# A change to a kernel

A Trainium2 kernel in raw Bass. Each change is traced through the code before it is run; then its result is given, and at the end why.

## The inputs

From the reference program:

~~~python
kernel_name = 'mk_gnn_preln_d1_gnn_r64_00b106'
_drawn_inputs = setup_inputs
def setup_inputs(seed: int=0):
    np.random.seed(seed)
    _w = jnp.asarray
    def _rec_inputs():
        import jax
        import jax.numpy as jnp
        _gk = jax.random.key(seed)
        x = -0.0003713 + 1 * jax.random.normal(jax.random.fold_in(_gk, 1), (100000, 128), jnp.float32)
        src = jax.random.randint(jax.random.fold_in(_gk, 2), (25000,), 0, 100000, jnp.int32)
        dst = jnp.minimum((100000 * jax.random.uniform(jax.random.fold_in(_gk, 3), (25000,)) ** 2.0).astype(jnp.int32), 99999)
        _o = jnp.argsort(dst, stable=True)
        src = src[_o]
        dst = dst[_o]
        return (x, src, dst)
    x, src, dst = _rec_inputs()
    def _L0_gnn_setup():
        import jax, jax.numpy as jnp
        import numpy as np
        N = 100000
        E = 15625
        D_IN = 128
        D_OUT = 128
        key = jax.random.key(seed)
        ks = jax.random.split(key, 6)
        ego_embedding = jax.random.normal(ks[0], (N, D_IN), dtype=jnp.float32)
        norm = jax.random.uniform(ks[1], (N, 1), dtype=jnp.float32)
        src = jax.random.randint(ks[2], (E,), 0, N, dtype=jnp.int32)
        dst = jax.random.randint(ks[3], (E,), 0, N, dtype=jnp.int32)
        s = 1.0 / np.sqrt(D_IN)
        W1 = jax.random.uniform(ks[4], (D_IN, D_OUT), dtype=jnp.float32, minval=-s, maxval=s)
        W2 = jax.random.uniform(ks[5], (D_IN, D_OUT), dtype=jnp.float32, minval=-s, maxval=s)
        return {'ego_embedding': ego_embedding, 'norm': norm, 'src': src, 'dst': dst, 'W1': W1, 'W2': W2}
    _L0_gnn_all = _L0_gnn_setup()
    _L0_gnn_in = {k: v for k, v in _L0_gnn_all.items() if k in ('W1', 'W2')}
    del _L0_gnn_all
    return {'x': x, 'src': src, 'dst': dst, 'L0_gnn_W1': _L0_gnn_in['W1'], 'L0_gnn_W2': _L0_gnn_in['W2']}
def setup_inputs(seed=0):
    import zlib
    import numpy as np
    out = dict(_drawn_inputs(seed))
    spreads = {}
    factors = {'L0_gnn_W2': 3.703}
    for name, (base, spread) in spreads.items():
        noise = np.random.default_rng([zlib.crc32(name.encode()), seed]).standard_normal(out[name].shape)
        drawn = base * np.exp(spread * noise) if base else spread * noise
        out[name] = jnp.asarray(drawn.astype(out[name].dtype))
    for name, factor in factors.items():
        out[name] = (out[name] * factor).astype(out[name].dtype)
    return out
~~~

## The kernel

This version passes the check below. Parts that the changes do not touch are left out, as marked.

~~~python
from contextlib import ExitStack
import numpy as np
import concourse.bass as bass
from concourse import mybir
ALU = mybir.AluOpType
ACT = mybir.ActivationFunctionType
AX = mybir.AxisListType
F32 = mybir.dt.float32
F16 = mybir.dt.float16
BF16 = mybir.dt.bfloat16
I32 = mybir.dt.int32
P = 128
D = 128
# ... lines 14 to 16 left out
TD = 16
TE = 4
TS = TD + 2 * TE
NQ = TD // 4
BUFS = 4
XBUFS = 12
UN = 12
class Step:
    def __init__(self, blk, r):
        self.blk, self.r = blk, r
    def __call__(self, d=0):
        return self.blk * UN + (self.r + d)
    def buf(self, d=0, n=BUFS):
        return (self.r + d) % n
    def dma(self, d=0, per=1, n=BUFS):
        return (self.blk * (UN // n) + ((self.r + d) // n + 1)) * (16 * per)
def gnn_preln_kernel(nc, x, src, dst, W1, W2, out):
    N = x.shape[0]
    E = src.shape[0]
    CH = P * TD
    STEPS = -(-N // CH)
    G = STEPS * TE
    assert G * P >= E and D == x.shape[1]
    LASTP = (N - (STEPS - 1) * CH) // TD
    assert (STEPS - 1) * CH + LASTP * TD == N
    Q = G // 2
    QW = 2 * P
# ... lines 44 to 61 stand in the diff
    CW = 4 * P
    padded = nc.dram_tensor("padded_edges", [2, GP], I32).ap()
    sdst = nc.dram_tensor("sorted_dst", [GP + 2, 1], I32).ap()
    ssrc = nc.dram_tensor("sorted_src", [GP + 2, 1], I32).ap()
    flagd = nc.dram_tensor("late_flag", [1, 1], I32).ap()
    lated = nc.dram_tensor("edge_rows", [Q * P, 2 * D], F32).ap()
    with ExitStack() as ctx:
        def sb(name, shape, dt=F32):
            return ctx.enter_context(nc.sbuf_tensor(name, shape, dt))
        def sem(name):
            return ctx.enter_context(nc.semaphore(name))
        def sems(name, n=BUFS):
            return [sem(f"{name}{i}") for i in range(n)]
        ident = sb("ident", [P, P])
# ... lines 76 to 80 left out
        xin = sb("xin", [P, BUFS, TD * D])
        ybuf = sb("ybuf", [P, BUFS, TD * D])
        xo = sb("xo", [P, 2, TD * D])
# ... lines 84 to 90 stand in the diff
        hdt = sb("hdt", [P, 2, TE * P])
        agg = sb("agg", [P, 2, TE * P])
        prod = sb("prod", [P, 2, TE * P])
        msg = sb("msg", [P, 2, TE * D])
        ye = sb("ye", [P, BUFS, TE * D])
        oe = sb("oe", [P, BUFS, TE, D])
        bst = sb("bst", [P, 2, TS * 3])
        mean = bst[:, :, 1::3]
        m2 = bst[:, :, 2::3]
        guard = sb("guard", [P, BUFS, TD + TE])
# ... lines 101 to 126 stand in the diff
        urow = sb("urow", [1, Q])
        umax = sb("umax", [1, 1])
        ufli = sb("ufli", [1, 1], I32)
        lrow = sb("lrow", [P, 2, 2 * D])
# ... lines 131 to 143 stand in the diff
        crowi = crow.bitcast(I32)
        place = xin[:, 2, CW:CW + 1].bitcast(I32)
        placek = xin[:, 2, CW + 1:CW + 5]
        tie = xin[:, 2, CW + 5:CW + 9]
        guardi = xin[0:1, 2, CW + 9:CW + 10].bitcast(I32)
        thr, dcf, cacc, rank = (xin[:, 2, 3 * P * 2 + k * G:3 * P * 2 + (k + 1) * G] for k in range(4))
        ecol = xin[:, 3, 0:3 * G].bitcast(I32).rearrange("p (g c) -> p g c", c=3)
        estage = xin[:, 3, 3 * G:3 * G + 6].bitcast(I32).rearrange("p (b c) -> p b c", b=2)
        pt = ctx.enter_context(nc.psum_tensor("pt", [P, 2, 512], F32))
        pu = ctx.enter_context(nc.psum_tensor("pu", [P, 2, 512], F32))
        pe_s = ctx.enter_context(nc.psum_tensor("pe_s", [P, 512], F32))
        pe_d = ctx.enter_context(nc.psum_tensor("pe_d", [P, 512], F32))
        pe_m = ctx.enter_context(nc.psum_tensor("pe_m", [P, 512], F32))
        pe_x = ctx.enter_context(nc.psum_tensor("pe_x", [P, 512], F32))
        turned = [pt[:, 0, :], pt[:, 1, :], pu[:, 0, :], pu[:, 1, :], pe_s[:], pe_d[:], pe_m[:], pe_x[:]]
# ... lines 159 to 173 left out
        s_totalrow = sem("s_totalrow")
        s_totals = sem("s_totals")
# ... lines 176 to 192 stand in the diff
        s_urow = sem("s_urow")
        s_uflag = sem("s_uflag")
# ... lines 195 to 205 left out
        u_back = sem("u_back")
        x_loaded = sems("x_loaded")
        x_loaded2 = sems("x_loaded2_")
# ... lines 209 to 215 stand in the diff
        staged = sem("staged")
        sstaged = sem("sstaged")
        bn_done = sem("bn_done")
        sd_ready = sem("sd_ready")
        rs_chain = sem("rs_chain")
# ... lines 221 to 235 left out
        d2_ready = sem("d2_ready")
        dd_ready = sem("dd_ready")
        rd_ready = sem("rd_ready")
        f_done = sem("f_done")
        late_got = sems("late_got", 2)
# ... lines 241 to 250 left out
        def has(i, d):
            return i is None or 0 <= i + d < STEPS
# ... lines 253 to 258 left out
        def _(sp):
            sp.dma_start(w1[:], W1).then_inc(s_w, 16)
            sp.dma_start(w2[:], W2).then_inc(s_w, 16)
            sp.wait_ge(s_filled, 1)
            flat = lambda t, a, b, q: t[a:b].rearrange("(q w) -> q w", q=q)
            sp.dma_start(nat[0:QF, 0, :], flat(dst, 0, QF * QW, QF)).then_inc(s_nat, 16)
            sp.dma_start(nat[QF:Q, 0, 0:QR], flat(dst, QF * QW, E, 1)).then_inc(s_nat, 16)
            sp.dma_start(nat[0:1, 1, 1:QW], flat(dst, 0, QW - 1, 1)).then_inc(s_nat, 16)
            sp.dma_start(nat[1:QF, 1, :], flat(dst, QW - 1, QF * QW - 1, QF - 1)).then_inc(s_nat, 16)
            sp.dma_start(nat[QF:Q, 1, 0:QR + 1], flat(dst, QF * QW - 1, E, 1)).then_inc(s_nat, 16)
            sp.dma_start(nat[0:QF, 2, :], flat(dst, 1, QF * QW + 1, QF)).then_inc(s_nat, 16)
# ... lines 270 to 291 stand in the diff
                    src_rows, np_ = chunk(x, s, i, 0)
                    for half, loaded in enumerate((x_loaded, x_loaded2)):
                        f = slice(half * TD * D // 2, (half + 1) * TD * D // 2)
                        sp.dma_start(xin[0:np_, s.buf(), f], src_rows[:, f]).then_inc(loaded[s.buf()], 16)
                    sp.dma_start(
# ... lines 297 to 302 stand in the diff
                    sp.dma_start(dst_rows, xo[0:np_, s.buf(-4, 2), :]).then_inc(out_stored[s.buf(-4)], 16)
                    sp.dma_start(lated[bass.ds(s(-4) * (2 * P), 2 * P), :].rearrange("(h p) w -> p h w", h=2),
                                 oe[:, s.buf(-4), :, :].rearrange("p (h t) f -> p h (t f)", h=2)
                                 ).then_inc(late_stored[s.buf(-4)], 16)
            steps(sp, do, STEPS + 3)
            for b in range(BUFS):
                n = len(range(b, STEPS, BUFS))
                sp.wait_ge(out_stored[b], 16 * n)
                sp.wait_ge(late_stored[b], 16 * n)
# ... lines 312 to 318 stand in the diff
                               pattern=[[-1, P]], channel_multiplier=1).then_inc(s_ident, 1)
            pool.wait_ge(s_uflag, 1)
            unsorted = pool.value_load(ufli[:], min_val=0, max_val=1)
            with pool.If(unsorted > 0):
                pool.wait_ge(u_begin, 1)
                for a, row in enumerate((0, 3)):
                    pool.dma_start(padded[a].rearrange("(q w) -> q w", q=Q), nat[:, row, :]).then_inc(u_pad, 16)
# ... lines 326 to 336 left out
                for at in (0, GP + 1):
                    pool.dma_start(sdst[at:at + 1, :], guardi).then_inc(u_guard, 16)
                def load_chunk(c):
                    pool.dma_start(crowi, padded[0, bass.ds(c * CW, CW)].rearrange("(o w) -> o w", o=1)
                                   .to_broadcast([P, CW])).then_inc(u_row, 16)
# ... lines 342 to 362 left out
                put_group(0, 0, first=True)
                with pool.Fori(0, G // 2 - 1) as half:
                    put_group(half * 2 + 1, 1)
                    put_group(half * 2 + 2, 0)
                put_group(G - 1, 1, last=True)
                pool.wait_ge(u_put, 32 * G)
                pool.wait_ge(u_guard, 32)
# ... lines 370 to 378 stand in the diff
                                        bounds_check=limit, oob_is_err=False).then_inc(done, 16)
            def scatter(rows, index, done):
                pool.indirect_dma_start(out=out, out_offset=bass.IndirectOffsetOnAxis(ap=index, axis=0),
                                        in_=rows, in_offset=None,
# ... lines 383 to 393 stand in the diff
                if has(i, d - XBUFS):
                    pool.wait_ge(relu_done, s(d - XBUFS + 1))
                    pool.wait_ge(f_done, s(d - XBUFS + 1))
                after = d - XBUFS + 1
                if has(i, after):
# ... lines 399 to 405 stand in the diff
                for k in range(TE):
# ... lines 407 to 426 stand in the diff
                if has(i, -3):
                    b = s.buf(-3)
                    pool.wait_ge(f_done, s(-2))
                    pool.wait_ge(out_stored[b], s.dma(-3))
                    if has(i, -4):
                        pool.wait_ge(out_stored[s.buf(-4)], s.dma(-4))
                    if has(i, -6):
                        pool.wait_ge(scattered[s.buf(-6)], s.dma(-6, TE))
# ... lines 435 to 447 left out
            with pool.If(late > 0):
                def bring(q, b):
                    pool.tensor_copy(lstage[:, b, :], idl[:, bass.ds(q, 1), :].rearrange("p o h -> p (o h)")
                                     ).then_inc(lstaged, 1)
                    pool.dma_start(lrow[:, b, :], lated[bass.ds(q * P, P), :]).then_inc(late_got[b], 16)
# ... lines 453 to 470 left out
        def _(dve):
            link = [0]
            def chain(ins):
# ... lines 474 to 490 stand in the diff
            dve.tensor_scalar(nident[:], ident[:], -1.0, None, ALU.mult).then_inc(s_const, 1)
            dve.wait_ge(s_nat, 16 * 9)
# ... lines 493 to 508 stand in the diff
                dve.tensor_tensor(nl, nat[:, 0, :], nat[:, 2, :], ALU.is_equal)
                dve.tensor_copy(nf16[:], nf)
                chain(dve.tensor_tensor_scan(cloc, nf, onesq, 0.0, ALU.mult, ALU.add))
                dve.tensor_copy(endc[:, 0:1], cloc[:, QW - 1:QW])
                dve.tensor_copy(endc[:, 2:3], nf[:, 0:1])
                dve.scalar_tensor_tensor(endc[:, 1:2], cloc[:, QW - 1:QW], float(QW), nf[:, 0:1],
                                         ALU.is_equal, ALU.mult)
# ... lines 516 to 531 left out
            with dve.If(unsorted > 0):
                ulink = [0]
                def uchain(ins, after=0):
                    ulink[0] += 1
                    ins.then_inc(u_ch, 1)
                    dve.wait_ge(u_ch, ulink[0] + after)
# ... lines 538 to 551 left out
                with dve.Fori(0, GP // CW) as c:
# ... lines 553 to 556 left out
                    dve.tensor_copy(thr[:, bass.ds(c * 4, 4)], dcf[:, bass.ds(c * 4, 4)]).then_inc(u_ch, 1)
                    with dve.Fori(0, G) as g:
                        dve.wait_ge(u_ch, c * each + g + (before + 1))
                        dve.tensor_scalar(cjunk, crowf, thr[:, bass.ds(g, 1)], None, ALU.is_lt, ALU.add,
                                          accum_out=cacc[:, bass.ds(g, 1)]).then_inc(u_ch, 1)
                    for k in range(4):
                        dve.wait_ge(u_ch, c * each + (before + 1 + G + k))
                        dve.scalar_tensor_tensor(cjunk, crowf, dcf[:, bass.ds(c * 4 + k, 1)], masks[:, k, :],
                                                 ALU.is_equal, ALU.mult, accum_out=tie[:, k:k + 1]).then_inc(u_ch, 1)
                    dve.wait_ge(u_ch, c * each + (before + 1 + G + 4))
                    dve.tensor_tensor(rank, rank, cacc, ALU.add).then_inc(u_ch, 1)
                    dve.wait_ge(u_ch, c * each + (before + 2 + G + 4))
                    dve.tensor_tensor(rank[:, bass.ds(c * 4, 4)], rank[:, bass.ds(c * 4, 4)], tie, ALU.add
                                      ).then_inc(u_ch, 1)
# ... lines 571 to 577 stand in the diff
            for k in range(3):
                dve.tensor_copy(rows[0:1, k, 0:Q], pe_s[0:1, k * P:k * P + Q])
            chain(dve.tensor_reduce(rows[0:1, 5, 0:1], pe_s[0:1, 3 * P:3 * P + Q], AX.X, ALU.max))
            dve.tensor_copy(fli[:], rows[0:1, 5, 0:1]).then_inc(s_late, 1)
            chain(dve.tensor_tensor_scan(rows[0:1, 3, 0:Q], rows[0:1, 1, 0:Q], rows[0:1, 0, 0:Q], 0.0,
                                         ALU.mult, ALU.add))
            dve.tensor_tensor(rows[0:1, 4, 1:Q], rows[0:1, 2, 1:Q], rows[0:1, 3, 0:Q - 1], ALU.mult).then_inc(s_carryrow, 1)
# ... lines 585 to 591 left out
            dve.tensor_scalar(endc[:, 6:7], cloc[:, 0:1], 0.0, None, ALU.is_equal).then_inc(s_firstc, 1)
            chain(dve.tensor_scalar(fsm, cloc, 0.0, None, ALU.is_equal))
            dve.wait_ge(s_firsts, 1)
            for k in range(2):
                last = dve.tensor_copy(rows[0:1, 6 + k, 0:Q], pe_s[0:1, k * P:k * P + Q])
            chain(last)
            dve.tensor_tensor_scan(rows[0:1, 8, Q - 1::-1], rows[0:1, 7, Q - 1::-1], rows[0:1, 6, Q - 1::-1], 0.0,
                                   ALU.mult, ALU.add).then_inc(s_totalrow, 1)
            dve.wait_ge(s_totals, 1)
            chain(dve.tensor_copy(flr[:], pe_d[0:Q, 0:1]))
            dve.scalar_tensor_tensor(natf[:, 7, :], fsm, flr[:, 0:1], cloc, ALU.mult, ALU.add
# ... lines 603 to 641 stand in the diff
                b = s.buf(d)
                dve.wait_ge(x_loaded[b], s.dma(d))
                for t in range(0, TD, 2):
                    if t == TD // 2:
                        dve.wait_ge(x_loaded2[b], s.dma(d))
                    row_pair(s, d, t, xin[:, b, t * D:(t + 2) * D].rearrange("p (r f) -> p f r", r=2))
            def stats_edges(s, d):
                e = s.buf(d, XBUFS)
                dve.wait_ge(xs_got[e], s.dma(d, TE, XBUFS))
                for t in range(0, TE, 2):
                    row_pair(s, d, TD + t, xs[:, e, t:t + 2, :].rearrange("p r f -> p f r"))
                dve.wait_ge(xd_got[e], s.dma(d, TE, XBUFS))
# ... lines 654 to 672 left out
            for piece in (stats_dense, stats_edges, stats_guard):
                piece(Step(0, 0), 0)
            def do(s, i):
                if has(i, -1):
                    b, h, hp = s.buf(-1), s.buf(-1, 2), s.buf(-2, 2)
                    dve.wait_ge(et_done, s())
                    dve.wait_ge(same_loaded[b], s.dma(-1))
                    if has(i, -3):
# ... lines 681 to 687 stand in the diff
                    dve.tensor_tensor_scan(agg[:, h, :], same[:, b, :], pe_s[:], start, ALU.mult, ALU.add
                                           ).then_inc(scan_done, 1)
                if has(i, 0):
                    e, h = s.buf(0, XBUFS), s.buf(0, 2)
                    dve.wait_ge(sd_ready, s(1))
# ... lines 693 to 734 stand in the diff
                    out_edges(s, 0, TE)
# ... lines 736 to 741 stand in the diff
                    dve.scalar_tensor_tensor(ye[:, s.buf(-1), :], mb, SLOPE, mb, ALU.mult, ALU.max
                                             ).then_inc(ye_done, 1)
# ... lines 744 to 766 stand in the diff
                    if q >= 2 or has(i, -1):
                        act.wait_ge(m_done, s() * NQ + (q - 1))
                    act.activation(ct[:, q % 2, :], pt[:, q % 2, :], ACT.Relu).then_inc(t_evac, 1)
                def copy_quarter(q):
                    act.wait_ge(m_done, s() * NQ + (q + 1))
                    act.copy(ybuf[:, s.buf(), q * 512:(q + 1) * 512], pu[:, q % 2, :]).then_inc(u_evac, 1)
                def relu_rows(to, rows, scale, bias):
                    for t in range(TE):
                        last = act.activation(to[:, t, :], rows[:, t, :], ACT.Relu, bias=bias[:, t:t + 1],
                                              scale=scale[:, t:t + 1])
                    return last
                def squares(first, last):
                    b = s.buf(-1)
                    for t in range(first, last):
                        act.activation(junk[:, t, :], ybuf[:, b, t * D:(t + 1) * D], ACT.Square,
                                       accum_out=ss[:, b, t:t + 1])
                if has(i, 0):
# ... lines 784 to 786 left out
                    act.activation(sd[:], m2[:, s.buf(0, 2), TD:TS], ACT.Sqrt, scale=1.0 / D, bias=eps[:, 0:1]
                                   ).then_inc(sd_ready, 1)
                if has(i, -1):
                    act.wait_ge(et_done, s())
# ... lines 791 to 798 stand in the diff
                    relu_quarter(1)
                    if has(i, -4):
                        act.wait_ge(f_done, s(-3))
                    copy_quarter(0)
                if has(i, -2):
                    b = s.buf(-2)
                    act.wait_ge(ye_done, s(-1))
                    for t in range(TE):
                        last = act.activation(junk[:, TD + t, :], ye[:, b, t * D:(t + 1) * D], ACT.Square,
                                              accum_out=ss[:, b, TD + t:TD + t + 1])
                    last.then_inc(ss_done, 1)
                if has(i, 0):
                    e, h = s.buf(0, XBUFS), s.buf(0, 2)
                    act.wait_ge(affine_ready, s(1))
                    if has(i, -2):
                        act.wait_ge(et_done, s(-1))
# ... lines 815 to 825 stand in the diff
                    copy_quarter(2)
                if has(i, -1):
# ... lines 828 to 839 left out
        def _(pe):
# ... lines 841 to 846 left out
            pe.matmul(pe_d[0:Q, 0:1], rows[0:1, 4, 0:Q], ones[0:1, 0:1], start=True, stop=True).then_inc(s_carry, 1)
            pe.wait_ge(s_firstc, 1)
            for k in range(2):
                last = pe.matmul(pe_s[0:1, k * P:k * P + Q], endc[:, 5 + k:6 + k], ident[0:Q, 0:Q], start=True, stop=True)
            last.then_inc(s_firsts, 1)
# ... lines 852 to 879 stand in the diff
                        pe.wait_ge(t_evac, s() * NQ + (q - 1))
                    for t in range(4):
                        f = slice(t * D, (t + 1) * D)
                        col = q * 4 + t
                        pe.matmul(pt[:, q % 2, f], xin[:, s.buf(), col * D:(col + 1) * D], ident[:],
# ... lines 885 to 888 left out
                def mul_quarter(q):
# ... lines 890 to 892 left out
                    for t in range(4):
                        f = slice(t * D, (t + 1) * D)
                        last = pe.matmul(pu[:, q % 2, f], ct[:, q % 2, f], w1[:], start=True, stop=True)
                    last.then_inc(m_done, 1)
                if has(i, 0):
                    pe.wait_ge(bn_done, s(1))
# ... lines 899 to 904 stand in the diff
                if has(i, -1):
                    h = s.buf(-1, 2)
# ... lines 907 to 910 left out
                    for t in range(TE):
                        f = slice(t * D, (t + 1) * D)
                        pe.matmul(pe_m[:, f], hdt[:, h, f], w1[:], start=True, stop=False)
# ... lines 914 to 919 stand in the diff
                    h = s.buf(0, 2)
# ... lines 921 to 943 left out
~~~

## The check

Each version is built for the chip and then run in the instruction-level simulator with its race detector on. The run must end, and the outputs must be finite and agree with the reference within bounds. A version can fail by a data race, a semaphore race, a deadlock, NaN or inf, wrong values, a read of memory that it has not written, or a refusal by the build. The simulator fills memory that was never written with NaN and refuses most reads of bytes that still belong to an earlier tile.

## Change 1, to the kernel above

~~~diff
--- before.py
+++ after.py
@@ -44,18 +44,17 @@
     QF = E // QW
     QR = E - QF * QW
     assert QF == Q - 1 and 0 < QR < QW
-    LO = 2 * P
-    J = -(-N // LO)
-    HU = 12
-    assert (G - BUFS) % HU == 0
-    TURNS = (G - BUFS) // HU
+    RW = G
+    RL = E - (P - 1) * RW
+    assert 0 < RL <= RW and 2 * RW + TE <= 512
+    BEYOND = 1 << 17
+    assert N < BEYOND
     PAD = float(1 << 20)
     EARLY = XBUFS - 3
     SKIPS = (4, 8)
     AHEAD = EARLY - len(SKIPS)
-    NORMS = 3
     LOOPS = (STEPS - 1 - AHEAD) // UN
-    ntab = nc.dram_tensor("norm_table", [LO * J, 1], F32).ap()
+    srcd = nc.dram_tensor("src_rows", [Q, QW], F32).ap()
     nfd = nc.dram_tensor("same_segment", [Q, QW], BF16).ap()
     unsortd = nc.dram_tensor("unsorted_rows", [Q, 1], F32).ap()
     GP = G * P
@@ -84,7 +83,15 @@
         ct = sb("ct", [P, 2, 4 * D])
         xs = sb("xs", [P, XBUFS, TE, D])
         xd = sb("xd", [P, XBUFS, TE, D])
-        nsrc = sb("nsrc", [P, XBUFS, TE])
+        srow = sb("srow", [P, BUFS, TE * P])
+        ge = sb("ge", [P, 2, 2, TE * P], F16)
+        first = sb("first", [P, 1])
+        ftab = sb("ftab", [P, 2, RW], F16)
+        fcar = sb("fcar", [P, 1], F16)
+        fcarf = sb("fcarf", [P, 1])
+        s4 = sb("s4", [P, Q, 2])
+        cnt = sb("cnt", [P, TE])
+        deg = sb("deg", [P, TE])
         same = sb("same", [P, BUFS, TE * P], BF16)
         hs = sb("hs", [P, 2, TE, D])
         hd = sb("hd", [P, 2, TE, D])
@@ -101,26 +108,23 @@
         sd = sb("sd", [P, 2 * TE])
         rs = sb("rs", [P, 2, 2 * TE])
         scs = sb("scs", [P, 2, TE])
-        norms = sb("norms", [P, TE])
         bia = sb("bia", [P, 2, 2 * TE])
         ss = sb("ss", [P, BUFS, TD + TE])
-        d2 = sb("d2", [P, TD + TE])
-        dd = sb("dd", [P, TD + TE])
-        rd = sb("rd", [P, TD + TE])
+        d2 = sb("d2", [P, TD + 2 * TE])
+        dd = sb("dd", [P, TD + 2 * TE])
+        rd = sb("rd", [P, TD + 2 * TE])
         junk = sb("junk", [P, TD + TE, D], BF16)
-        idx = sb("idx", [P, STEPS, 4, 2, 2], I32)
+        cjk = sb("cjk", [P, RW], BF16)
+        idx = sb("idx", [P, STEPS, 3, 2, 2], I32)
         idl = sb("idl", [P, Q, 2], I32)
-        lohi = sb("lohi", [P, 2, Q, 2])
         nd = sb("nd", [P, Q, 2])
-        stage = sb("stage", [P, XBUFS, 3 * TE], I32)
+        stage = sb("stage", [P, XBUFS, 2 * TE], I32)
         sstage = sb("sstage", [P, BUFS, TE], I32)
         lstage = sb("lstage", [P, 2, 2], I32)
         nf16 = sb("nf16", [Q, QW], BF16)
-        iotaf = sb("iotaf", [P, J], F16)
         rowi = sb("rowi", [Q, 2], I32)
         lim = sb("lim", [Q, 1])
         endc = sb("endc", [Q, 7])
-        rows = sb("rows", [1, 9, P])
         flr = sb("flr", [Q, 1])
         fli = sb("fli", [1, 1], I32)
         ucol = sb("ucol", [Q, 1])
@@ -131,13 +135,10 @@
         nat = xo[0:Q, 1, 0:5 * QW].bitcast(I32).rearrange("q (a w) -> q a w", a=5)
         natf = xo[0:Q, 0, :].rearrange("q (a w) -> q a w", a=8)
         df, nf, nl, cloc, fsm, flf, onesq, ioq = (ye[0:Q, k // 2, k % 2 * QW:(k % 2 + 1) * QW] for k in range(8))
-        iotai = oe[:, 0, :, :].rearrange("p t f -> p (t f)")[:, 0:J].bitcast(I32)
-        ohl = ybuf[:, 0, 0:BUFS * LO // 2].bitcast(F16).rearrange("p (b j) -> p b j", b=BUFS)
-        ohh = ybuf[:, 1, 0:BUFS * J // 2].bitcast(F16).rearrange("p (b j) -> p b j", b=BUFS)
-        ohd = ybuf[:, 2, 0:LO].bitcast(F16)[:, 0:J]
-        tabs = hdt[:].rearrange("p b f -> p (b f)")[:, 0:2 * J]
-        tabq = agg[:].rearrange("p b f -> p (b f)")[:, 0:2 * J]
-        ndq = prod[:, 0, 0:2 * Q]
+        rows = ybuf[0:1, 0, 0:9 * P].rearrange("o (r p) -> o r p", r=9)
+        iotai = oe[:, 0, :, :].rearrange("p t f -> p (t f)")[:, 0:QW].bitcast(I32)
+        fdp = xo[:, 1, 5 * QW:5 * QW + 2 * RW].bitcast(I32).rearrange("p (a w) -> p a w", a=2)
+        fdd = xo[:, 1, 5 * QW + 2 * RW:5 * QW + 3 * RW].bitcast(I32)
         masks = xin[:, 0, :].rearrange("p (k w) -> p k w", k=4)
         crow, crowf, cjunk, cio = (xin[:, 1, k * CW:(k + 1) * CW] for k in range(4))
         cioi = xin[:, 2, 0:CW].bitcast(I32)
@@ -176,17 +177,9 @@
         s_natf = sem("s_natf")
         s_turn = sem("s_turn")
         s_idx = sem("s_idx")
-        s_cnt = sem("s_cnt")
-        s_ndq = sem("s_ndq")
-        s_oh = sem("s_oh")
-        s_ohd = sem("s_ohd")
-        s_oha = sem("s_oha")
-        s_ohu = sem("s_ohu")
-        s_tab = sem("s_tab")
-        s_tabq = sem("s_tabq")
-        s_tabr = sem("s_tabr")
-        s_ntab = sem("s_ntab")
         s_nfd = sem("s_nfd")
+        s_fd = sem("s_fd")
+        s_ftab = sem("s_ftab")
         s_flag = sem("s_flag")
         s_unsorted = sem("s_unsorted")
         s_udram = sem("s_udram")
@@ -209,7 +202,11 @@
         same_loaded = sems("same_loaded")
         xs_got = sems("xs_got", XBUFS)
         xd_got = sems("xd_got", XBUFS)
-        nsrc_got = sems("nsrc_got", XBUFS)
+        srow_loaded = sems("srow_loaded")
+        ge_done = sem("ge_done")
+        lk_done = sem("lk_done")
+        cnt_done = sem("cnt_done")
+        dg_chain = sem("dg_chain")
         out_stored = sems("out_stored")
         late_stored = sems("late_stored")
         scattered = sems("scattered")
@@ -270,22 +267,30 @@
             sp.dma_start(nat[QF:Q, 2, 0:QR - 1], flat(dst, QF * QW + 1, E, 1)).then_inc(s_nat, 16)
             sp.dma_start(nat[0:QF, 3, :], flat(src, 0, QF * QW, QF)).then_inc(s_nat, 16)
             sp.dma_start(nat[QF:Q, 3, 0:QR], flat(src, QF * QW, E, 1)).then_inc(s_nat, 16)
+            for a, at in ((0, 0), (1, 1)):
+                for lo, hi in ((0, 112), (112, P - 1)):
+                    sp.dma_start(fdp[at + lo:at + hi, a, :], flat(dst, lo * RW, hi * RW, hi - lo)).then_inc(s_fd, 16)
+            sp.dma_start(fdp[P - 1:P, 0, 0:RL], flat(dst, (P - 1) * RW, E, 1)).then_inc(s_fd, 16)
             sp.wait_ge(s_unsorted, 1)
             sp.dma_start(unsortd, ucol[:]).then_inc(s_udram, 16)
             sp.wait_ge(s_udram, 16)
             sp.dma_start(urow[:], unsortd.rearrange("q o -> o q")).then_inc(s_urow, 16)
             sp.wait_ge(s_natf, 1)
             sp.dma_start(nfd, nf16[:]).then_inc(s_nfd, 16)
+            sp.dma_start(srcd, natf[:, 0, :]).then_inc(s_nfd, 16)
             sp.wait_ge(s_late, 1)
             sp.dma_start(flagd, fli[:]).then_inc(s_flag, 16)
-            sp.wait_ge(s_nfd, 16)
+            sp.wait_ge(s_nfd, 32)
             same_flat = nfd.rearrange("q w -> (q w)")
+            src_flat = srcd.rearrange("q w -> (q w)")
+            def load_srow(s, d):
+                sp.dma_start(
+                    srow[:, s.buf(d), :],
+                    src_flat[bass.ds(s(d) * (TE * P), TE * P)].rearrange("(o w) -> o w", o=1).to_broadcast([P, TE * P]),
+                ).then_inc(srow_loaded[s.buf(d)], 16)
+            for i in range(3):
+                load_srow(Step(0, 0), i)
             def do(s, i):
-                if i == BUFS:
-                    sp.wait_ge(s_tabr, 1)
-                    for h in range(2):
-                        sp.dma_start(ntab[h * P * J:(h + 1) * P * J, :].rearrange("(p j) o -> p (j o)", p=P),
-                                     tabs[:, h * J:(h + 1) * J]).then_inc(s_ntab, 16)
                 if has(i, 0):
                     if has(i, -4):
                         sp.wait_ge(f_done, s(-3))
@@ -297,6 +302,10 @@
                         same[:, s.buf(), :],
                         same_flat[bass.ds(s() * (TE * P), TE * P)].rearrange("(o w) -> o w", o=1).to_broadcast([P, TE * P]),
                     ).then_inc(same_loaded[s.buf()], 16)
+                if has(i, 3):
+                    if has(i, -1):
+                        sp.wait_ge(ge_done, s())
+                    load_srow(s, 3)
                 if has(i, -4):
                     sp.wait_ge(f_done, s(-3))
                     dst_rows, np_ = chunk(out, s, i, -4)
@@ -312,7 +321,7 @@
         @block.gpsimd
         def _(pool):
             pool.memset(ident[:], 0.0).then_inc(s_zero, 1)
-            pool.iota(iotai, pattern=[[1, J]], base=0, channel_multiplier=0)
+            pool.iota(iotai, pattern=[[1, QW]], base=0, channel_multiplier=0)
             pool.iota(rowi[:, 0:1], pattern=[[0, 1]], base=0, channel_multiplier=1).then_inc(s_iota, 1)
             pool.wait_ge(s_zero, 1)
             pool.affine_select(out=ident[:], in_=ident[:], compare_op=ALU.not_equal, fill=1.0, base=0,
@@ -370,9 +379,12 @@
                 for row, (rows_of, at) in enumerate(((sdst, 1), (sdst, 0), (sdst, 2), (ssrc, 1))):
                     pool.dma_start(nat[:, row, :], rows_of[at:at + GP, :].rearrange("(q w) o -> q (w o)", q=Q)
                                    ).then_inc(u_back, 16)
+                pool.wait_ge(s_fd, 16 * 5)
+                for a in range(2):
+                    pool.dma_start(fdp[a:P, a, :], sdst[1:1 + (P - a) * RW, :].rearrange("(q w) o -> q (w o)", w=RW)
+                                   ).then_inc(u_back, 16)
             pool.wait_ge(s_idx, 1)
             row_limit = pool.to_reg(N - 1)
-            tab_limit = pool.to_reg(LO * J - 1)
             def gather(to, rows, index, limit, done):
                 pool.indirect_dma_start(out=to, out_offset=None, in_=rows,
                                         in_offset=bass.IndirectOffsetOnAxis(ap=index, axis=0),
@@ -383,11 +395,11 @@
                                         bounds_check=row_limit, oob_is_err=False).then_inc(done, 16)
             def stage_gather(s, d):
                 pool.tensor_copy(stage[:, s.buf(d, XBUFS), :],
-                                 idx[:, bass.ds(s(d), 1), 0:3, :, :].rearrange("p o a q h -> p (o a q h)")
+                                 idx[:, bass.ds(s(d), 1), 0:2, :, :].rearrange("p o a q h -> p (o a q h)")
                                  ).then_inc(staged, 1)
             def stage_scatter(s, d):
                 pool.tensor_copy(sstage[:, s.buf(d), :],
-                                 idx[:, bass.ds(s(d), 1), 3:4, :, :].rearrange("p o a q h -> p (o a q h)")
+                                 idx[:, bass.ds(s(d), 1), 2:3, :, :].rearrange("p o a q h -> p (o a q h)")
                                  ).then_inc(sstaged, 1)
             def gather_rows(s, i, d):
                 b = s.buf(d, XBUFS)
@@ -399,7 +411,6 @@
                     used = s.buf(after, XBUFS)
                     pool.wait_ge(xs_got[used], s.dma(after, TE, XBUFS))
                     pool.wait_ge(xd_got[used], s.dma(after, TE, XBUFS))
-                    pool.wait_ge(nsrc_got[used], s.dma(after, TE, XBUFS))
                 pool.wait_ge(staged, s(d + 1))
                 if has(i, d + 1):
                     stage_gather(s, d + 1)
@@ -407,20 +418,11 @@
                     gather(xs[:, b, k, :], x, stage[:, b, k:k + 1], row_limit, xs_got[b])
                 for k in range(TE):
                     gather(xd[:, b, k, :], x, stage[:, b, TE + k:TE + k + 1], row_limit, xd_got[b])
-            def gather_norms(s, d):
-                b = s.buf(d, XBUFS)
-                for k in range(TE):
-                    gather(nsrc[:, b, k:k + 1], ntab, stage[:, b, 2 * TE + k:2 * TE + k + 1], tab_limit, nsrc_got[b])
             stage_gather(Step(0, 0), 0)
             stage_scatter(Step(0, 0), 0)
             for i in range(EARLY):
                 gather_rows(Step(0, i), i, 0)
-            pool.wait_ge(s_ntab, 32)
-            for i in range(NORMS):
-                gather_norms(Step(0, i), 0)
             def do(s, i):
-                if has(i, NORMS):
-                    gather_norms(s, NORMS)
                 ahead = AHEAD if i is None or i >= UN else EARLY - sum(j <= i for j in SKIPS)
                 if has(i, ahead) and i not in SKIPS:
                     gather_rows(s, i, ahead)
@@ -474,17 +476,19 @@
                 link[0] += 1
                 ins.then_inc(s_ch, 1)
                 dve.wait_ge(s_ch, link[0])
+            dve.memset(fdp[:, 0, :], BEYOND)
+            dve.memset(fdp[:, 1, :], 0)
             dve.memset(nat[:, 0, :], int(PAD))
             dve.memset(nat[:, 1:3, :], -1)
             dve.memset(nat[:, 3, :], 0).then_inc(s_filled, 1)
             dve.memset(eps[:], EPS)
             dve.memset(ones[:], 1.0)
-            dve.memset(rows[:], 0.0)
+            dve.memset(rows, 0.0)
             dve.memset(onesq, 1.0)
             dve.memset(guard[:], NORM_MIN * NORM_MIN)
+            dve.memset(d2[:], 1.0)
             dve.wait_ge(s_iota, 1)
-            dve.tensor_copy(iotaf[:], iotai)
-            dve.tensor_scalar(ioq, iotai[0:Q, 0:QW], 1.0, None, ALU.add)
+            dve.tensor_scalar(ioq, iotai[0:Q, :], 1.0, None, ALU.add)
             chain(dve.tensor_scalar(rowi[:, 1:2], rowi[:, 0:1], 1, None, ALU.logical_shift_right))
             dve.tensor_scalar(lim[:], rowi[:, 1:2], float(CH), float(CH - 1), ALU.mult, ALU.add)
             dve.wait_ge(s_ident, 1)
@@ -493,16 +497,7 @@
             dve.scalar_tensor_tensor(flf, nat[:, 1, :], 0.0, nat[:, 0, :], ALU.add, ALU.is_gt, accum_out=ucol[:]
                                      ).then_inc(s_unsorted, 1)
             def local(chain):
-                chain(dve.tensor_scalar(nat[:, 4, :], nat[:, 0, :], LO - 1, None, ALU.bitwise_and))
-                chain(dve.tensor_copy(natf[:, 5, :], nat[:, 4, :]))
-                chain(dve.tensor_scalar(nat[:, 4, :], nat[:, 0, :], 8, None, ALU.logical_shift_right))
-                chain(dve.tensor_copy(natf[:, 6, :], nat[:, 4, :]))
-                chain(dve.tensor_scalar(nat[:, 4, :], nat[:, 3, :], LO - 1, None, ALU.bitwise_and))
                 dve.tensor_copy(natf[:, 0, :], nat[:, 3, :])
-                chain(dve.tensor_copy(cloc, nat[:, 4, :]))
-                chain(dve.tensor_scalar(nat[:, 4, :], nat[:, 3, :], 8, None, ALU.logical_shift_right))
-                chain(dve.tensor_copy(fsm, nat[:, 4, :]))
-                dve.scalar_tensor_tensor(natf[:, 2, :], cloc, float(J), fsm, ALU.mult, ALU.add)
                 chain(dve.tensor_copy(df, nat[:, 0, :]))
                 dve.tensor_scalar(natf[:, 1, :], df, float(N - 1), None, ALU.min)
                 chain(dve.tensor_tensor(nf, nat[:, 0, :], nat[:, 1, :], ALU.is_equal))
@@ -571,7 +566,7 @@
                 dve.wait_ge(u_ch, GP // CW * each + before)
                 dve.tensor_scalar(ecol[:, :, 0], rank, 1.0, None, ALU.add).then_inc(u_rank, 1)
                 dve.wait_ge(u_rank, 1)
-                dve.wait_ge(u_back, 64)
+                dve.wait_ge(u_back, 96)
                 local(lambda ins: uchain(ins, GP // CW * each))
             dve.tensor_copy(endc[:, 3:4], endc[:, 0:1]).then_inc(s_endc, 1)
             dve.wait_ge(s_ends, 1)
@@ -603,39 +598,60 @@
                                      ).then_inc(s_natf, 1)
             dve.wait_ge(s_turn, 1)
             for h in range(2):
-                for a in range(8):
+                for a in range(5):
                     col = turned[a][:, h * P:h * P + Q]
-                    if a < 4:
+                    if a < 3:
                         dve.tensor_copy(idx[:, :, a, :, h], col.rearrange("p (b q) -> p b q", q=2))
-                    elif a == 4:
+                    elif a == 3:
                         dve.tensor_copy(idl[:, :, h], col)
-                    elif a < 7:
-                        dve.tensor_copy(lohi[:, a - 5, :, h], col)
                     else:
                         last = dve.tensor_copy(nd[:, :, h], col)
+                dve.tensor_scalar(s4[:, :, h], turned[0][:, h * P:h * P + Q], 0.25, None, ALU.mult)
             last.then_inc(s_idx, 1)
-            dve.wait_ge(s_idx, 1)
-            dve.wait_ge(s_ndq, 1)
-            dve.reciprocal(nd[:].rearrange("p q h -> p (q h)"), ndq)
-            col = lohi[:].rearrange("p a q h -> p a (q h)")
-            def onehot(g, k, wait):
-                if wait:
-                    dve.wait_ge(s_ohu, g - (BUFS - 1))
-                last = dve.tensor_scalar(ohl[:, k, :], iotaf[:, 0:LO], col[:, 0, bass.ds(g, 1)], None, ALU.is_equal)
-                if k < BUFS - 1:
-                    last = dve.tensor_scalar(ohh[:, k, :], iotaf[:], col[:, 1, bass.ds(g, 1)], None, ALU.is_equal)
-                last.then_inc(s_oh, 1)
-            for k in range(BUFS):
-                onehot(k, k, False)
-            with dve.Fori(0, TURNS) as b:
-                for k in range(HU):
-                    onehot(b * HU + (BUFS + k), k % BUFS, True)
-            dve.wait_ge(s_ohu, G)
-            dve.tensor_scalar(tabs[:, 0:J], pt[:, 0, 0:J], 1.0, None, ALU.max)
-            dve.tensor_scalar(tabs[:, J:2 * J], pt[:, 1, 0:J], 1.0, None, ALU.max).then_inc(s_tab, 1)
-            dve.wait_ge(s_tabq, 1)
-            dve.reciprocal(tabs, tabq).then_inc(s_tabr, 1)
+            dve.wait_ge(s_fd, 16 * 5)
+            chain(dve.tensor_scalar(fdp[:], fdp[:], BEYOND, None, ALU.min))
+            chain(dve.tensor_copy(first[:], fdp[:, 0, 0:1]))
+            chain(dve.memset(first[0:1, :], -1.0))
+            dve.tensor_scalar(cjk[:], fdp[:, 1, :], first[:, 0:1], None, ALU.is_equal, ALU.add, accum_out=fcarf[:])
+            chain(dve.tensor_tensor(fdd, fdp[:, 0, :], fdp[:, 1, :], ALU.subtract))
+            dve.tensor_copy(fcar[:], fcarf[:])
+            dve.tensor_scalar(fdp[:, 0, :], fdd, 7, None, ALU.logical_shift_right)
+            chain(dve.tensor_scalar(fdp[:, 1, :], fdd, 127, None, ALU.bitwise_and))
+            dve.tensor_scalar(ftab[:, 0, :], fdp[:, 0, :], 32.0, None, ALU.mult)
+            dve.tensor_scalar(ftab[:, 1, :], fdp[:, 1, :], 0.25, None, ALU.mult).then_inc(s_ftab, 1)
             ndf = nd[:].rearrange("p q h -> p (q h)")
+            s4f = s4[:].rearrange("p q h -> p (q h)")
+            def row_masks(s, d, i=None):
+                h = s.buf(d, 2)
+                dve.wait_ge(srow_loaded[s.buf(d)], s.dma(d))
+                if i is None or i + d >= 2:
+                    dve.wait_ge(lk_done, s(d - 1) * 2)
+                dve.tensor_scalar(ge[:, h, 0, :], srow[:, s.buf(d), :], first[:, 0:1], None, ALU.is_ge)
+                dve.tensor_scalar(ge[:, h, 1, :], srow[:, s.buf(d), :], first[:, 0:1], None, ALU.is_equal
+                                  ).then_inc(ge_done, 1)
+            def count_pair(s, d, half):
+                dve.wait_ge(lk_done, s(d) * 2 + (half + 1))
+                for k in range(2):
+                    last = dve.tensor_scalar(cjk[:], pe_x[:, k * RW:(k + 1) * RW],
+                                             s4f[:, bass.ds(s(d) * TE + (half * 2 + k), 1)], None,
+                                             ALU.is_equal, ALU.add, accum_out=cnt[:, half * 2 + k:half * 2 + k + 1])
+                last.then_inc(cnt_done, 1)
+            def degrees(s, d):
+                dve.wait_ge(cnt_done, s(d) * 2 + 2)
+                dve.scalar_tensor_tensor(deg[:], cnt[:], 1.0, pe_x[:, 2 * RW:2 * RW + TE], ALU.max, ALU.add
+                                         ).then_inc(dg_chain, 1)
+                dve.wait_ge(dg_chain, s(d + 1))
+                return dve.tensor_tensor(d2[:, TD + TE:TD + 2 * TE], deg[:], ndf[:, bass.ds(s(d) * TE, TE)], ALU.mult)
+            for d in range(2):
+                row_masks(Step(0, 0), d, 0)
+            for half in range(2):
+                count_pair(Step(0, 0), 0, half)
+            degrees(Step(0, 0), 0).then_inc(d2_ready, 1)
+            row_masks(Step(0, 0), 2, 0)
+            for half in range(2):
+                count_pair(Step(0, 0), 1, half)
+            dve.wait_ge(dd_ready, 1)
+            dve.reciprocal(rd[:], dd[:]).then_inc(rd_ready, 1)
             def row_pair(s, d, at, rows):
                 return dve.bn_stats(bst[:, s.buf(d, 2), at * 3:(at + 2) * 3], rows)
             def stats_dense(s, d):
@@ -681,7 +697,6 @@
                         dve.wait_ge(em_done, s(-2))
                     if i == 1:
                         start = 0.0
-                        dve.wait_ge(s_tabr, 1)
                     else:
                         dve.wait_ge(scan_done, s(-1))
                         start = agg[:, hp, TE * P - 1:TE * P]
@@ -693,42 +708,45 @@
                     if has(i, -2):
                         dve.wait_ge(relu_done, s(-1))
                     dve.reciprocal(rs[:, h, :], sd[:]).then_inc(rs_chain, 1)
-                    dve.wait_ge(nsrc_got[e], s.dma(0, TE, XBUFS))
-                    dve.tensor_tensor(norms[:], nsrc[:, e, :], ndf[:, bass.ds(s() * TE, TE)], ALU.mult
-                                      ).then_inc(rs_chain, 1)
                 if has(i, -1):
                     hh = s.buf(-1, 2)
                     dve.wait_ge(scan_done, s())
                     dve.wait_ge(hdt_done, s())
                     dve.tensor_tensor(prod[:, hh, :], agg[:, hh, :], hdt[:, hh, :], ALU.mult).then_inc(prod_done, 1)
                 if has(i, 0):
-                    dve.wait_ge(rs_chain, s() * 3 + 2)
-                    dve.tensor_tensor(scs[:, h, :], rs[:, h, 0:TE], norms[:], ALU.mult).then_inc(rs_chain, 1)
+                    dve.wait_ge(rs_chain, s() * 2 + 1)
+                    dve.wait_ge(rd_ready, s(1))
+                    dve.tensor_tensor(scs[:, h, :], rs[:, h, 0:TE], rd[:, TD + TE:TD + 2 * TE], ALU.mult
+                                      ).then_inc(rs_chain, 1)
                     dve.scalar_tensor_tensor(bia[:, h, TE:2 * TE], mean[:, h, TD + TE:TS], -1.0, rs[:, h, TE:2 * TE],
                                              ALU.mult, ALU.mult)
                 if has(i, -2):
                     dve.wait_ge(ss_done, s(-1))
-                    dve.tensor_tensor(d2[:], ss[:, s.buf(-2), :], guard[:, s.buf(-2), :], ALU.max).then_inc(d2_ready, 1)
-                if has(i, 0):
-                    dve.wait_ge(rs_chain, s() * 3 + 3)
+                    last = dve.tensor_tensor(d2[:, 0:TD + TE], ss[:, s.buf(-2), :], guard[:, s.buf(-2), :], ALU.max)
+                if has(i, 1):
+                    last = degrees(s, 1)
+                last.then_inc(d2_ready, 1)
+                if has(i, 0):
+                    dve.wait_ge(rs_chain, s() * 2 + 2)
                     dve.scalar_tensor_tensor(bia[:, h, 0:TE], mean[:, h, TD:TD + TE], -1.0, scs[:, h, :],
                                              ALU.mult, ALU.mult).then_inc(affine_ready, 1)
                 if has(i, -1):
                     yb = ybuf[:, s.buf(-1), :]
                     dve.wait_ge(u_evac, s() * NQ)
                     dve.scalar_tensor_tensor(yb, yb, SLOPE, yb, ALU.mult, ALU.max).then_inc(y_done, 1)
+                if has(i, 2):
+                    count_pair(s, 2, 0)
                 if has(i, 1):
                     if has(i, -1):
                         dve.wait_ge(t_done, s() * NQ)
                     stats_dense(s, 1)
                     stats_edges(s, 1)
-                if has(i, -2):
-                    dve.wait_ge(dd_ready, s(-1))
-                    dve.reciprocal(rd[:], dd[:]).then_inc(rd_ready, 1)
+                dve.wait_ge(dd_ready, s(2))
+                dve.reciprocal(rd[:], dd[:]).then_inc(rd_ready, 1)
                 if has(i, 1):
                     stats_guard(s, 1)
                 if has(i, -2):
-                    dve.wait_ge(rd_ready, s(-1))
+                    dve.wait_ge(rd_ready, s(2))
                     if has(i, -6):
                         dve.wait_ge(scattered[s.buf(-2)], s.dma(-6, TE))
                         dve.wait_ge(late_stored[s.buf(-2)], s.dma(-6))
@@ -736,6 +754,10 @@
                     if has(i, -4):
                         dve.wait_ge(out_stored[s.buf(-4)], s.dma(-4))
                     out_dense(s).then_inc(f_done, 1)
+                if has(i, 2):
+                    count_pair(s, 2, 1)
+                if has(i, 3):
+                    row_masks(s, 3)
                 if has(i, -1):
                     mb = msg[:, s.buf(-1, 2), :]
                     dve.wait_ge(msg_done, s())
@@ -744,23 +766,8 @@
             steps(dve, do, STEPS + 1)
         @block.scalar
         def _(act):
-            act.wait_ge(s_idx, 1)
-            act.activation(ndq, nd[:].rearrange("p q h -> p (q h)"), ACT.Sqrt).then_inc(s_ndq, 1)
-            def onehot(g, turn, first=False):
-                if not first:
-                    act.wait_ge(s_oha, turn)
-                act.activation(ohd, iotaf[:], ACT.Abs, scale=-1.0,
-                               bias=lohi[:].rearrange("p a q h -> p a (q h)")[:, 1, bass.ds(g, 1)]).then_inc(s_ohd, 1)
-                act.wait_ge(s_ohd, turn + 1)
-                if not first:
-                    act.wait_ge(s_ohu, g - (BUFS - 1))
-                act.activation(ohh[:, BUFS - 1, :], ohd, ACT.Relu, scale=-1.0, bias=1.0).then_inc(s_oha, 1)
-            onehot(BUFS - 1, 0, first=True)
-            with act.Fori(0, TURNS) as b:
-                for k in range(HU // BUFS):
-                    onehot(b * HU + (2 * BUFS - 1 + k * BUFS), b * (HU // BUFS) + (k + 1))
-            act.wait_ge(s_tab, 1)
-            act.activation(tabq, tabs, ACT.Sqrt).then_inc(s_tabq, 1)
+            act.wait_ge(d2_ready, 1)
+            act.activation(dd[:], d2[:], ACT.Sqrt).then_inc(dd_ready, 1)
             def do(s, i):
                 def relu_quarter(q):
                     act.wait_ge(t_done, s() * NQ + (q + 1))
@@ -791,8 +798,6 @@
                     if has(i, -3):
                         act.wait_ge(em_done, s(-2))
                         act.wait_ge(prod_done, s(-2))
-                    if i in (1, 2):
-                        act.wait_ge(s_ntab, 32)
                     act.copy(hdt[:, s.buf(-1, 2), :], pe_d[:]).then_inc(hdt_done, 1)
                 if has(i, 0):
                     relu_quarter(0)
@@ -815,11 +820,9 @@
                     relu_rows(hs[:, h], xs[:, e], scs[:, h], bia[:, h, 0:TE])
                     relu_quarter(2)
                     copy_quarter(1)
-                if has(i, -2):
-                    act.wait_ge(d2_ready, s(-1))
-                    if has(i, -3):
-                        act.wait_ge(rd_ready, s(-2))
-                    act.activation(dd[:], d2[:], ACT.Sqrt).then_inc(dd_ready, 1)
+                act.wait_ge(d2_ready, s(2))
+                act.wait_ge(rd_ready, s(1))
+                act.activation(dd[:], d2[:], ACT.Sqrt).then_inc(dd_ready, 1)
                 if has(i, 0):
                     relu_rows(hd[:, h], xd[:, e], rs[:, h, TE:2 * TE], bia[:, h, TE:2 * TE]).then_inc(relu_done, 1)
                     relu_quarter(3)
@@ -852,28 +855,34 @@
             pe.wait_ge(s_totalrow, 1)
             pe.matmul(pe_d[0:Q, 0:1], rows[0:1, 8, 1:Q + 1], ones[0:1, 0:1], start=True, stop=True).then_inc(s_totals, 1)
             pe.wait_ge(s_natf, 1)
-            for a in range(8):
+            for a, row in enumerate((0, 1, 3, 4, 7)):
                 for h in range(2):
-                    last = pe.transpose(turned[a][:, h * P:h * P + Q], natf[:, a, h * P:(h + 1) * P], ident[0:Q, 0:Q])
+                    last = pe.transpose(turned[a][:, h * P:h * P + Q], natf[:, row, h * P:(h + 1) * P], ident[0:Q, 0:Q])
             last.then_inc(s_turn, 1)
             pe.wait_ge(s_idx, 1)
-            def count(g, k, first, final, turn):
-                pe.wait_ge(s_oh, g + 1)
-                if k == BUFS - 1:
-                    pe.wait_ge(s_oha, turn + 1)
-                for h in range(2):
-                    last = pe.matmul(pt[:, h, 0:J], ohl[:, k, h * P:(h + 1) * P], ohh[:, k, :], start=first, stop=final)
-                last.then_inc(s_ohu, 1)
-            def count_turn(b, final=False):
-                for k in range(HU):
-                    count(b * HU + (BUFS + k), k % BUFS, False, final and k == HU - 1, b * (HU // BUFS) + (1 + k // BUFS))
-            for k in range(BUFS):
-                count(k, k, k == 0, False, 0)
-            with pe.Fori(0, TURNS - 1) as b:
-                count_turn(b)
-            count_turn(TURNS - 1, final=True)
-            pe.wait_ge(s_tab, 1)
+            pe.wait_ge(s_ftab, 1)
             pe.wait_ge(s_w, 32)
+            def lookup(s, d, half, i=None):
+                h = s.buf(d, 2)
+                if half == 0:
+                    pe.wait_ge(ge_done, s(d + 1))
+                if half or i is None or i + d > 0:
+                    pe.wait_ge(cnt_done, s(d) * 2 + half)
+                for k in range(2):
+                    edges = slice((half * 2 + k) * P, (half * 2 + k + 1) * P)
+                    for part in range(2):
+                        last = pe.matmul(pe_x[:, k * RW:(k + 1) * RW], ge[:, h, 0, edges], ftab[:, part, :],
+                                         start=part == 0, stop=part == 1)
+                if half:
+                    if i is None or i + d > 0:
+                        pe.wait_ge(dg_chain, s(d))
+                    for k in range(TE):
+                        last = pe.matmul(pe_x[:, 2 * RW + k:2 * RW + k + 1], ge[:, h, 1, k * P:(k + 1) * P], fcar[:],
+                                         start=True, stop=True)
+                last.then_inc(lk_done, 1)
+            for d in range(2):
+                for half in range(2):
+                    lookup(Step(0, 0), d, half, 0)
             def do(s, i):
                 def turn_quarter(q):
                     if q >= 2 or has(i, -1):
@@ -899,6 +908,9 @@
                     turn_quarter(0)
                     turn_quarter(1)
                     mul_quarter(0)
+                if has(i, 2):
+                    lookup(s, 2, 0)
+                if has(i, 0):
                     turn_quarter(2)
                     mul_quarter(1)
                     turn_quarter(3)
@@ -914,6 +926,8 @@
                         pe.matmul(pe_m[:, f], agg[:, h, f], w1[:], start=False, stop=False)
                         last = pe.matmul(pe_m[:, f], prod[:, h, f], w2[:], start=False, stop=True)
                     last.then_inc(em_done, 1)
+                if has(i, 2):
+                    lookup(s, 2, 1)
                 if has(i, 0):
                     mul_quarter(2)
                     mul_quarter(3)
~~~

### Trace

1. Hunks in order.
- Constants: `RW = G`, `RL`, `BEYOND`; DRAM `srcd` replaces `ntab`.
- New SBUF `srow, ge, first, ftab, fcar, fcarf, s4, cnt, deg, cjk`; `d2/dd/rd` gain TE columns; `idx`, `stage` shrink; `rows` moves into `ybuf`; `fdp`, `fdd` are views of `xo[:, 1]`.
- New semaphores `s_fd, s_ftab, srow_loaded, ge_done, lk_done, cnt_done, dg_chain`.
- SP: five `fdp` loads, `srcd` store, `load_srow`.
- Pool: shorter iota, two `fdp` reloads, norm gathers removed.
- DVE: memsets, table, `row_masks`, `count_pair`, `degrees`, recounted `d2_ready/dd_ready/rd_ready/rs_chain`.
- ACT: one-hot code removed, Sqrt every step.
- PE: five transposed rows, `lookup` into `pe_x`.

2. Numbers. CH = 2048, STEPS = 49, G = RW = 196, Q = 98, QW = 256, RL = 25000 − 127·196 = 108, 2·196 + 4 = 396 ≤ 512. `fdp` takes columns 1280 to 1672 of `xo[:, 1]`, `fdd` 1672 to 1868, both below 2048 and past `nat`. `rows` takes 1152 of 2048. SBUF growth: `srow` 8192 B, `ge` 4096 B, `ftab`, `s4` 784 B each, `cjk` 392 B, against `rows` 4608 B, `lohi` 1568 B, `idx` 784 B, `iotaf` 782 B removed: about 5.4 KiB net. Some allocations are left out, so the total cannot be formed.

3. `fdp` loads. Both memsets precede `.then_inc(s_filled, 1)` on the DVE queue and SP waits on `s_filled`. For a=0 partitions 0–126 plus `fdp[127, 0, 0:108]`; for a=1 partitions 1–127. Five DMAs give 80, matching `s_fd, 16 * 5`. Pool's two reloads raise `u_back` from 64 to 96 and follow its own `s_fd` wait. `s_nfd` is waited only at 32.

4. Values. fdd holds dst[j] − dst[j − 196]; summing over partitions with first ≤ src telescopes to the row of partition p*. Hi part: (fdd>>7)·32 ≤ 1024·32 = 32768, integers up to 1024 times a power of two, exact in fp16; lo part ≤ 31.75 in quarters, exact. The sum is dst/4, compared with `s4` = src/4. `fcar` adds previous-row matches where first equals src; partition 0 has first = −1, giving 0. When carry > 0 the node is first of row p*, so cnt ≥ 1 and max(cnt,1) + carry is the degree. rsqrt(deg·nd) equals the removed product.

5. Table chain on DVE. Does `tensor_copy(fcar, fcarf)` read the accumulator unordered? The chained `fdd` subtract follows the accumulating op, and its wait precedes the copy. Does the shift overwrite `fdp[:, 0]` under a reader? Readers are all before that wait. The `bitwise_and` is chained before `ftab` reads both halves. `fcar` precedes `s_ftab`. `s4` h=0 precedes the `s_idx` instruction, h=1 follows it; the next chain waits on a later DVE instruction before `count_pair` reads it, and likewise for `nd` with `wait_ge(s_idx, 1)` removed. PE overwrites `pt[:, 0]` only after `s_ftab`, incremented after the `s4` reads.

6. Prologue progress. DVE: masks 0, 1 give `ge_done` = 2. PE lookup(0,0) needs 1, `lk_done` = 1; count_pair gives `cnt_done` = 1; lookup(0,1) gives 2; `cnt_done` = 2. `degrees(0)` gives `dg_chain` = 1, `d2_ready` = 1. `row_masks(2, i=0)` waits `lk_done` ≥ s(1)·2 = 2, met. lookup(1,0) waits `cnt_done` 2; lookup(1,1) waits 3 and `dg_chain` ≥ 1; `lk_done` = 4, `cnt_done` = 4. ACT gives `dd_ready` = 1, DVE `rd_ready` = 1. All are reachable.

7. Loop counts. Step i: `d2_ready` reaches i+2, ACT waits s(2) and `rd_ready` ≥ i+1; DVE waits `dd_ready` ≥ i+2; `rd_ready` reaches i+2. `last` is defined for every step: has(1) for i ≤ 47, has(−2) for 2 ≤ i ≤ 50. The ACT `steps` bound is left out. Does `d2` get rewritten under the Sqrt? DVE waited `dd_ready` i+1 in step i−1. Is `rd` rewritten under `scs`? The `rs_chain` s·2+2 wait lies between. `rs_chain` has two increments per step, matching both waits. `srow` slot (i+3)%4 last held step i−1, read by mask number i: `ge_done` ≥ s(). `ge` slot for step i+3 waits `lk_done` ≥ 2(i+2), covering lookup i+1.

8. `pe_x` bank, columns 0–391 against 392–395. `degrees(s, d)` reads `pe_x[:, 2*RW:2*RW+TE]` after `cnt_done` ≥ 2d+2. `lookup(d+1, half 0)` waits only `ge_done` and `cnt_done` ≥ 2(d+1), the same value; the `dg_chain` wait sits under `if half:`. Prologue: when `cnt_done` reaches 2, `ge_done` is already 2, so PE starts matmuls into `pe_x[:, 0:392]` while DVE issues `degrees(0)` reading columns 392–395 of the same bank, all four quadrants. Nothing orders the two. The Trainium skill, "PSUM — Partial Sum Buffer", states that a TensorE write and a VectorE read on one bank and quadrant collide even at disjoint columns. The bytes differ, and `start=True` clears bits, not data, so values stay right; the fault is a bank conflict.

9. Same pair in the loop. Step i: DVE `degrees(s, 1)`, PE `lookup(s, 2, 0)` waits `cnt_done` ≥ 2i+4, set at the end of DVE step i−1. PE first waits `bn_done` s(1), from DVE step i−1, then `t_evac` from ACT, whose first wait in step i is `sd_ready`'s source and `et_done`. `relu_quarter(0)` precedes ACT's `affine_ready` wait for s(1), so no chain passes through `degrees` of step i. For i = 0, 20 and 46 the pair is again unordered. In half 1, columns 0–391 are written after `cnt_done` 2d+1, columns 392–395 after `dg_chain` ≥ d; readers wait `lk_done`, which closes that half.

10. `cjk` and `cnt`. The two ops in `count_pair` write `cjk` back to back on DVE with no wait; passing ACT `junk` writes use distinct columns, and this same-engine write-after-write is a second candidate; the Trainium skill does not say it is unsafe. `cnt` is rewritten by `count_pair(s,2,0)` after `dg_chain` was waited.

11. Aliases and removed waits. `rows` in `ybuf[0, 0]`: last read by the PE matmul before `s_totals`; ACT's first `ybuf` write follows `m_done`. `xo[:, 1]` is rewritten by `out_dense` on DVE much later; `srcd` reads `xo[:, 0]`, and SP's `s_nfd` 32 wait precedes `srow_loaded`, which DVE waits. `xin` loads no longer depend on removed waits, as `s_tabr` stood only at i = BUFS. `iotai` in `oe` is read before many chains. The `ge` operands are fp16 against fp16 `ftab`, legal for PE; DVE ops take one PSUM input.

12. Weighing. Counts, values and slots close. The unordered PE write and DVE read on bank `pe_x` (step 8) has no ordering on any schedule and is first met in the prologue; the `cjk` rewrites rank below it and fall in the same class. The forecast is a data race by PSUM bank conflict, the remaining doubt being whether disjoint columns are tracked by bank.

Verdict before the run: it fails with a data race (chance of passing: 30 in 100).

### Result

The version failed with a data race.

~~~text
RaceCondition: Single-core race (core 0)
WRITE(cjk) without proper synchronization with prior op WRITE(cjk) which is DVE instruction #85, but this WRITE is only synchronized with DVE instructions through #82.
Prior Instruction I-2373 : DVE TensorScalarPtr wait:S[lk_done]>=1 out=[dt.bfloat16@cjk_set:[[196, 128], [1, 196]], dt.float32@cnt_set:[[4, 128], [1, 1]]] in=[dt.float32@pe_x_set:[[512, 128], [1, 196]], dt.float32@s4_set:[[196, 128], [1, 1]]] op0=AluOpType.is_equal reverse0=False op1=AluOpType.add reverse1=False apply_transpose=False is_tensor_scalar_addr=False is_scalar_tensor_tensor=False is_tensor_tensor_scan=False negate_second_output=False 
Current Instruction I-2374 : DVE TensorScalarPtr out=[dt.bfloat16@cjk_set:[[196, 128], [1, 196]], dt.float32@cnt_set+1:[[4, 128], [1, 1]]] in=[dt.float32@pe_x_set+196:[[512, 128], [1, 196]], dt.float32@s4_set+1:[[196, 128], [1, 1]]] op0=AluOpType.is_equal reverse0=False op1=AluOpType.add reverse1=False apply_transpose=False is_tensor_scalar_addr=False is_scalar_tensor_tensor=False is_tensor_tensor_scan=False negate_second_output=False  update:S[cnt_done]++1
~~~

## Trying a fix

Step 10 found it: `count_pair` at k = 1, I-2374, rewrites `cjk` behind I-2373, DVE #85, synchronised only through #82. Each k needs its own slot. Step 8's unordered bank access is mended too: `dg_chain` must be waited before half 0's matmuls.

~~~diff
--- before.py
+++ after.py
@@ -115,5 +115,5 @@
         rd = sb("rd", [P, TD + 2 * TE])
         junk = sb("junk", [P, TD + TE, D], BF16)
-        cjk = sb("cjk", [P, RW], BF16)
+        cjk = sb("cjk", [P, 2, RW], BF16)
         idx = sb("idx", [P, STEPS, 3, 2, 2], I32)
         idl = sb("idl", [P, Q, 2], I32)
@@ -613,5 +613,5 @@
             chain(dve.tensor_copy(first[:], fdp[:, 0, 0:1]))
             chain(dve.memset(first[0:1, :], -1.0))
-            dve.tensor_scalar(cjk[:], fdp[:, 1, :], first[:, 0:1], None, ALU.is_equal, ALU.add, accum_out=fcarf[:])
+            dve.tensor_scalar(cjk[:, 0, :], fdp[:, 1, :], first[:, 0:1], None, ALU.is_equal, ALU.add, accum_out=fcarf[:])
             chain(dve.tensor_tensor(fdd, fdp[:, 0, :], fdp[:, 1, :], ALU.subtract))
             dve.tensor_copy(fcar[:], fcarf[:])
@@ -633,5 +633,5 @@
                 dve.wait_ge(lk_done, s(d) * 2 + (half + 1))
                 for k in range(2):
-                    last = dve.tensor_scalar(cjk[:], pe_x[:, k * RW:(k + 1) * RW],
+                    last = dve.tensor_scalar(cjk[:, k, :], pe_x[:, k * RW:(k + 1) * RW],
                                              s4f[:, bass.ds(s(d) * TE + (half * 2 + k), 1)], None,
                                              ALU.is_equal, ALU.add, accum_out=cnt[:, half * 2 + k:half * 2 + k + 1])
@@ -867,4 +867,6 @@
                 if half == 0:
                     pe.wait_ge(ge_done, s(d + 1))
+                    if i is None or i + d > 0:
+                        pe.wait_ge(dg_chain, s(d))
                 if half or i is None or i + d > 0:
                     pe.wait_ge(cnt_done, s(d) * 2 + half)
@@ -875,6 +877,4 @@
                                          start=part == 0, stop=part == 1)
                 if half:
-                    if i is None or i + d > 0:
-                        pe.wait_ge(dg_chain, s(d))
                     for k in range(TE):
                         last = pe.matmul(pe_x[:, 2 * RW + k:2 * RW + k + 1], ge[:, h, 1, k * P:(k + 1) * P], fcar[:],
~~~

Each `cjk` slot is rewritten only after an `lk_done` wait whose lookup waited for the previous pair's `cnt_done`. The second slot adds 392 bytes per partition. The earlier `dg_chain` wait needs `degrees` of the same step, whose visible inputs come from PE work before `lookup(s, 2, 0)`, so no cycle shows. Left-out waits and a second hidden race remain the risk, smaller than the likelihood of passing. Chance of passing: 80 in 100.

The patched version passed the check.

The pass confirms that the two slots of `cjk` end the reported race; the `dg_chain` hunk was not tested alone, and the patched version was not run on a chip. By the code, each part of the patch removes the pair that it is aimed at. Given up: lookup half 0 overlapping `degrees`. "Each k needs its own slot" and "`dg_chain` must be waited" are too strong: a semaphore wait between the writes, or another semaphore raised by the read in `degrees`, would serve. "Each `cjk` slot is rewritten only after" fails once: slot 0's first rewrite, behind `fcarf`, rests on `chain`.

## Why change 1 failed

The rule comes from the message: the checker requires that two DVE writes of the same bytes have a wait or an explicit drain that orders them. It does not ask this of TensorE within one row tile: the two accumulating matmuls of `lookup` write the same columns with no wait between them, and the patched version passed. Before the change, the loops that rewrite the throwaway `cjunk` had it: a `dve.wait_ge(u_ch, ...)` stands before each write.

`cjk` is never read, so the order of its writes cannot change a value. The unordered `pe_x` access is a separate fault, which the Trainium skill page "PSUM — Partial Sum Buffer" counts as a collision on a chip; not run.

The trace in hindsight. The outcome was reached by a wrong cause. Step 10 saw the `cjk` pair but left it as "a second candidate"; the message settles that the checker refuses it.

Step 12 is false in "the `cjk` rewrites rank below it": both pairs are first met in the prologue, but the `cjk` pair runs at `lk_done` = 1, before `cnt_done` reaches 1, while step 8's pair needs `cnt_done` = 2.

Steps 8 and 9 describe a real unordered pair. The patched version lacks it, having moved `pe.wait_ge(dg_chain, s(d))` under `half == 0`. Whether the checker flags disjoint columns of one bank stays not run. Step 8's "so values stay right" does not hold for a chip: the page it cites says that colliding reads mostly return wrong data.

Step 2 is false in "about 5.4 KiB net": the terms it lists give 14248 − 7742 = 6506 B, about 6.4 KiB. This has no bearing on the outcome.

Step 11's "`s_tabr` stood only at i = BUFS" holds for SP alone: DVE also waited for `s_tabr` at `i == 1`. This has no bearing either.

Step 7 rested on the left-out ACT `steps` bound, step 9 partly on left-out ACT and PE lines.

To carry over. When a change adds DVE instructions that write the same bytes more than once, the throwaway main output of `accum_out` instructions included, check that a wait or an explicit drain orders each write after the one before it, or give the writes separate slices. Rank several unordered pairs by which one the waits let run first.
